# A change to a kernel

A Trainium2 kernel in raw Bass. Each change is traced through the code before it is run; then its result is given, and at the end why.

## The inputs

The reference program's inputs, by name, type and shape:

~~~text
x: float32 [3125, 256]
src: int32 [50000]
dst: int32 [50000]
edge_type_64: int32 [50000]
L0_gnn_fc1_w: float32 [256, 256]
L0_gnn_attn_l1: float32 [8, 32]
L0_gnn_attn_r1: float32 [8, 32]
L0_gnn_bias1: float32 [256]
L0_gnn_fc2_w: float32 [256, 256]
L0_gnn_attn_l2: float32 [1, 256]
L0_gnn_attn_r2: float32 [1, 256]
L0_gnn_bias2: float32 [256]
L0_gnn_wb0: float32 [256, 256]
L0_gnn_bb0: float32 [256]
L0_gnn_wb1: float32 [256, 512]
L0_gnn_bb1: float32 [256]
L1_gnn_query_emb: float32 [256]
L1_gnn_Wq: float32 [256, 256]
L1_gnn_bq: float32 [256]
L1_gnn_Wk: float32 [256, 256]
L1_gnn_bk: float32 [256]
L1_gnn_Wv: float32 [256, 256]
L1_gnn_bv: float32 [256]
L1_gnn_rel_w: float32 [64, 64]
L1_gnn_Wo: float32 [256, 256]
L1_gnn_bo: float32 [256]
L1_gnn_gamma: float32 [256]
L1_gnn_beta: float32 [256]
~~~

## The kernel

This version passes the check below. Parts that the changes do not touch are left out, as marked.

~~~python
import numpy as np
import concourse.bass as bass
from concourse import mybir
from contextlib import ExitStack
F32 = mybir.dt.float32
I32 = mybir.dt.int32
I16 = mybir.dt.int16
BF16 = mybir.dt.bfloat16
ALU = mybir.AluOpType
ACT = mybir.ActivationFunctionType
AX = mybir.AxisListType
P = 128
N, E, D, R = 3125, 50000, 256, 64
BLOCKS = -(-N // P)
NP = BLOCKS * P
TILES = -(-E // P)
TCH = -(-TILES // P)
GROUP = 8
SLOTS = 4
STEP = GROUP * SLOTS
ITEMS = -(-(TILES + BLOCKS - 1) // STEP) * STEP
GROUPS = ITEMS // GROUP
TURNS = ITEMS // STEP
ICH = -(-ITEMS // P)
LAST = ITEMS - (ICH - 1) * P
H1, H2, H3 = 8, 1, 4
UB = 5
PIECE = 23
ROW = 16
# ... lines 30 to 35 stand in the diff
AW = DEG + 1
EPS = 1e-5
class Count:
    def __init__(self, sem):
        self.sem, self.n, self.turn, self.per, self.at = sem, 0, None, 0, 0
    def enter(self, turn, per):
        self.turn, self.per, self.at = turn, per, self.n
    def leave(self, turns):
        assert self.n - self.at == self.per, (self.n - self.at, self.per)
        self.n = self.at + self.per * turns
        self.turn = None
    def add(self, k=1):
        self.n += k
    def value(self):
        return self.n if self.turn is None else self.turn * self.per + self.n
def graph_layers(nc, a, out):
    ctx = ExitStack()
    with ctx:
        def sb(name, shape, dt=F32):
            return ctx.enter_context(nc.sbuf_tensor(name, shape, dt))
        def sem(name):
            return ctx.enter_context(nc.semaphore(name))
# ... lines 58 to 63 left out
        row_names = ["dst", "block_dst", "src_low", "type"]
        sorted_d = dram("sorted_edges", (TILES * P, ROW), I32)
        rows_d = {k: dram("rows_" + k, (ITEMS, P), I16 if k == "dst" else BF16) for k in row_names}
        ident = sb("ident", [P, P])
        below = sb("below", [P, P])
        before_edge = sb("before_edge", [P, P])
        ones = sb("ones", [P, P])
        iota_free = sb("iota_free", [P, ITEMS])
        part_no = sb("part_no", [P, 1])
        minus_part_no = sb("minus_part_no", [P, 1])
        tile_no = sb("tile_no", [P, TCH])
        eps_col = sb("eps_col", [P, 1])
        src_i = sb("src_i", [P, ITEMS], I32)
        src_hi = sb("src_hi", [P, ITEMS])
        block_dst = sb("block_dst", [P, ITEMS])
        block_i = sb("block_i", [P, ITEMS], I32)
# ... lines 80 to 85 stand in the diff
        er_parts = sb("er_parts", [P, BLOCKS * 3 * H1], BF16)
        rel_parts = sb("rel_parts", [R, 3, R], BF16)
        query_parts = sb("query_parts", [P, 3, BLOCKS, D], BF16)
        scores = sb("scores", [P, ITEMS * H1])
        def by_item(heads):
            return scores[:, 0:ITEMS * heads].rearrange("p (h i) -> p i h", h=heads)
        rows = sb("rows", [P, SLOTS, GROUP, D])
# ... lines 93 to 96 left out
        row_slots = [rows[:, s] for s in range(SLOTS)] + [more_rows[:, s] for s in range(SLOTS)]
        index_slot = sb("index_slot", [P, 2 * SLOTS, GROUP], I32)
        w_a = sb("w_a", [P, 2, 3 * D])
        w_b = sb("w_b", [P, 2, D])
        w_el = sb("w_el", [P, 2, 2, H1])
        bias_row = sb("bias_row", [1, 3 * D])
        bias_parts = sb("bias_parts", [3, 3 * D], BF16)
        ones_parts = sb("ones_parts", [3, P], BF16)
        bias_all = sb("bias_all", [P, 2, D])
        rel_sb = sb("rel_sb", [R, R])
        bias1_col = sb("bias1_col", [P, 2])
# ... lines 108 to 119 left out
        ps = ctx.enter_context(nc.psum_tensor("ps", [P, 8, 512], F32))
# ... lines 121 to 126 left out
        item_f = v[5].rearrange("p (a i) -> p a i", a=4)
# ... lines 128 to 148 left out
        onehot = v[0].rearrange("p (s g d) -> p s g d", s=2, g=GROUP)
        weighted = v[1].rearrange("p (s g d) -> p s g d", s=2, g=GROUP)
# ... lines 151 to 181 left out
        phase = {k: sem("stage_done_" + k) for k in ["pe", "act", "dve", "sp"]}
# ... lines 183 to 192 left out
        node_act = sem("node_products_read_act")
        node_stored = [sem(f"node_rows_stored{j}") for j in range(UB)]
        variance = [sem(f"variance_made{k}") for k in range(2)]
# ... lines 196 to 202 stand in the diff
        bcast_in = [sem(f"item_rows_broadcast{s}") for s in range(2)]
        onehot_made = [sem(f"onehot_made{s}") for s in range(2)]
        score_mm = [sem(f"score_products_made{s}") for s in range(2)]
# ... lines 206 to 211 left out
        seg_small = sem("chunk_rows_made")
        seg_dve = sem("chunk_rows_used")
        seg_exp = sem("numerators_made")
# ... lines 215 to 221 stand in the diff
        def begin(eng, name, others):
            k = STAGES.index(name)
            for o in others:
                if k:
                    eng.wait_ge(phase[o], k)
# ... lines 227 to 257 left out
        def uses(n, s):
            return sum((GROUPS - 1 - s) // ring + 1 for ring in RINGS[0:n] if s < ring)
# ... lines 260 to 266 left out
        def _(sp):
            def end():
                sp.sem_inc(phase["sp"], 1)
# ... lines 270 to 280 left out
            after = a["dst"][1:E]
# ... lines 282 to 315 left out
            sp.dma_start(bias_all[:, 1, :], a["bb0"].broadcast_to([P, D])).then_inc(weights_in[0], 16)
# ... lines 317 to 324 left out
            def load_xt(stage_no):
                def go(t, j):
                    if not early(t, j, UB):
                        sp.wait_ge(node_mm, nth_block(t, j, stage_no, 1 - UB))
                    sp.dma_start(x_t[:, j], x_t_d[:, :, bass.ds((t * UB + j) * P, P)]).then_inc(x_loaded[j], 16)
                return go
            def load_x(t, j):
                if not early(t, j, UB):
                    sp.wait_ge(x_used, nth_block(t, j, 0, 1 - UB))
                sp.dma_start(x_n[:, j], a["x"][bass.ds((t * UB + j) * P, P), :]).then_inc(x_loaded[j], 16)
            def load_v(t, j):
                if not early(t, j, UB):
                    sp.wait_ge(x_used, nth_block(t, j, 1, 1 - UB))
                sp.dma_start(stage[:, j, 1], tab_v[bass.ds((t * UB + j) * P, P), :]).then_inc(x_loaded[j], 16)
            def store(stage_no, *tables):
                def go(t, j):
                    sp.wait_ge(node_act, nth_block(t, j, stage_no, 1))
                    for k, table in enumerate(tables):
                        sp.dma_start(table[bass.ds((t * UB + j) * P, P), :], stage[:, j, k]).then_inc(node_stored[j], 16)
# ... lines 344 to 348 left out
            for k, name in enumerate(["attn_l1", "attn_r1"]):
                sp.dma_start(attn[:, k, :], a[name].broadcast_to([P, D])).then_inc(weights_in[0], 16)
# ... lines 351 to 376 left out
            sp.dma_start(bias_all[:, 1, :], a["bb1"].broadcast_to([P, D])).then_inc(weights_in[1], 16)
            sp.dma_start(bias1_col[:], a["bias1"]).then_inc(weights_in[1], 16)
            for k, name in enumerate(["attn_l2", "attn_r2"]):
                sp.dma_start(attn[:, k, :], a[name].broadcast_to([P, D])).then_inc(weights_in[1], 16)
# ... lines 381 to 392 left out
            sp.dma_start(bias_all[:, 0, :], a["bias2"].broadcast_to([P, D])).then_inc(weights_in[2], 16)
# ... lines 394 to 408 left out
            for k, name in enumerate(["gamma", "beta"]):
                sp.dma_start(bias_all[:, k, :], a[name].broadcast_to([P, D])).then_inc(weights_in[3], 16)
            end()
            begin(sp, "final", ["dve", "pe", "act"])
# ... lines 413 to 415 left out
            def store_out(t, j):
                sp.wait_ge(out_made, nth_block(t, j, 0, 1))
                last = isinstance(t, int) and t * UB + j == BLOCKS - 1
                m = N - (BLOCKS - 1) * P if last else P
                sp.dma_start(out[bass.ds((t * UB + j) * P, m), :], stage[0:m, j, 0]).then_inc(node_stored[j], 16)
# ... lines 421 to 423 left out
        def _(pool):
            step = Count(pool_step)
            def did(ins):
                ins.then_inc(pool_step, 1)
                step.add()
                pool.wait_ge(pool_step, step.value())
            did(nc.gpsimd.memset(tiles_i[:, :, TCH - 1, :], 0))
            did(nc.gpsimd.memset(tiles_i[:, 1, TCH - 1, :], PAD_DST))
            did(nc.gpsimd.memset(next_i[:, TCH - 1, :], PAD_DST))
# ... lines 433 to 438 stand in the diff
            did(nc.gpsimd.memset(ident[:], 0.0))
            nc.gpsimd.affine_select(out=ident[:], in_=ident[:], compare_op=ALU.not_equal, fill=1.0, base=0,
                                    pattern=[[1, P]], channel_multiplier=-1)
            nc.gpsimd.affine_select(out=below[:], in_=ones[:], compare_op=ALU.is_gt, fill=0.0, base=0,
                                    pattern=[[1, P]], channel_multiplier=-1)
            nc.gpsimd.affine_select(out=before_edge[:], in_=ones[:], compare_op=ALU.is_gt, fill=0.0, base=0,
                                    pattern=[[-1, P]], channel_multiplier=1)
            nc.gpsimd.iota(iota_free[:], [[1, ITEMS]], base=0, channel_multiplier=0,
                           allow_small_or_imprecise_dtypes=True)
            nc.gpsimd.iota(part_no[:], [[0, 1]], base=0, channel_multiplier=1,
# ... lines 449 to 451 left out
            did(nc.gpsimd.tensor_scalar(minus_part_no[:], part_no[:], -1.0, None, ALU.mult))
            pool.sem_inc(consts, 1)
            pool.wait_ge(order_known, 1)
            unsorted = pool.value_load(order_flag[0:1, 0:1], min_val=0, max_val=1)
            with pool.If(unsorted != 0):
# ... lines 457 to 459 left out
                with nc.gpsimd.Fori(0, TILES) as t:
                    pool.wait_ge(sort_scattered, t * 16)
                    nc.gpsimd.tensor_copy(sort_record[:, 0:4], sort_cols[:, :, bass.ds(t, 1)]).then_inc(sort_copied, 1)
                    pool.wait_ge(sort_copied, t + 2)
                    pool.sem_inc(sort_ready, 1)
# ... lines 465 to 468 left out
                pool.sem_inc(sort_done, 1)
            def gathers(n, table, name):
                ring, turns, rest = RINGS[n], (GROUPS - 1) // RINGS[n], (GROUPS - 1) % RINGS[n] + 1
                pool.wait_ge(phase["sp"], STAGES.index(name) + 1)
                def indices(u, s):
                    for k in (s, s + 1):
                        pool.wait_ge(gathered[k], u * (16 * GROUP) + (uses(n, k) * 16 * GROUP))
                    nc.gpsimd.tensor_copy(
                        index_slot[:, s:s + 2].rearrange("p s g -> p (s g)"),
                        src_i[:, bass.ds(u * (ring * GROUP) + s * GROUP, 2 * GROUP)]).then_inc(pool_step, 1)
                def gather(u, s, ends):
                    if s % 2 == 0:
                        pool.wait_ge(pool_step, u * (ring // 2) + (s // 2 + 1 + step.n))
                    elif not ends:
                        indices(u + (s + 1) // ring, (s + 1) % ring)
                    pool.wait_ge(slot_used[s], u + (uses(n, s) + 1))
                    pool.sem_inc(slot_claimed, 1)
                    for g in range(GROUP):
                        nc.gpsimd.indirect_dma_start(
                            row_slots[s][:, g, :], None, table,
                            bass.IndirectOffsetOnAxis(ap=index_slot[:, s, g:g + 1], axis=0),
                        ).then_inc(gathered[s], 16)
                indices(0, 0)
                with nc.gpsimd.Fori(0, turns) as u:
                    for s in range(ring):
                        gather(u, s, False)
# ... lines 495 to 507 stand in the diff
        @block.tensor
        def _(pe):
            def end():
                pe.sem_inc(phase["pe"], 1)
            pe.wait_ge(consts, 2)
            pe.wait_ge(order_dve, 1)
            nc.tensor.matmul(ps[0:1, 7, 0:1], order_col[:, 0:1], ones[:, 0:1], start=True, stop=True).then_inc(order_pe, 1)
            pe.wait_ge(edge_dve, 1)
            nc.tensor.matmul(ps[:, 0, 0:TCH], below[:], tile_s[:, 4, :], start=True, stop=True)
            nc.tensor.matmul(ps[:, 1, 0:TCH], ones[:], tile_s[:, 4, :], start=True, stop=True).then_inc(edge_pe, 1)
            pe.wait_ge(edge_dve, 2)
            for k in range(5):
                for c in range(TCH):
                    lhs = tiles_f[:, k, c, :] if k < 3 else ones[:]
                    rhs = bsel[:, c, :] if k == 3 else sel[:, c, :]
                    last = nc.tensor.matmul(ps[:, k, 0:ITEMS], lhs, rhs, start=c == 0, stop=c == TCH - 1)
            last.then_inc(edge_pe, 1)
            pe.wait_ge(edge_dve, 3)
            for k in range(4):
                w = item_f[:, k, :] if k != 1 else block_dst[:]
# ... lines 528 to 533 stand in the diff
            begin(pe, "node1", ["dve", "act"])
            pe.wait_ge(weights_in[0], 5 * 16)
            pe.wait_ge(edge_dve, 5)
# ... lines 537 to 539 left out
            def terms(lhs, j):
                for k in range(2):
                    last = nc.tensor.matmul(ps[:, 3 + j, 256:272], lhs[:, j, k, :],
                                            w_el[:, k].rearrange("p a h -> p (a h)"), start=k == 0, stop=k == 1)
                return last
# ... lines 545 to 553 left out
            end()
            regs = [pe.alloc_register(f"pe_block{g}") for g in range(GROUP)]
            def blocks(u, s):
                pe.load(regs, block_i[0:1, bass.ds(u * STEP + s * GROUP, GROUP)])
                return [pe.snap(r, min_val=0, max_val=BLOCKS - 1) for r in regs]
            def gat_scores(layer, name, heads):
# ... lines 560 to 563 left out
                with nc.tensor.Fori(0, TURNS) as u:
                    for s in range(SLOTS):
                        bs = blocks(u, s)
                        pe.wait_ge(onehot_made[s % 2], nth(u, s) + (layer * HALF + 2))
                        pe.wait_ge(score_read[s % 2], nth(u, s) + (layer * HALF + 1))
                        for g in range(GROUP):
                            bank, at = s % 2 * 4 + g // 2, g % 2 * D
# ... lines 571 to 574 left out
                            last = nc.tensor.matmul(ps[:, bank, at + w:at + w + 3 * heads], onehot_t[:, s % 2, 1, e],
                                                    er_blocks[:, bass.ds(bs[g], 1), :].rearrange("p a x -> p (a x)"),
                                                    start=True, stop=True)
                        last.then_inc(score_mm[s % 2], 1)
# ... lines 579 to 581 left out
            def pair_scores(layer, name):
                begin(pe, name, ["dve", "act", "sp"])
                with nc.tensor.Fori(0, TURNS) as u:
                    for s in range(SLOTS):
                        bs = blocks(u, s)
                        pe.wait_ge(onehot_made[s % 2], nth(u, s) + (layer * HALF + 2))
                        for g in range(GROUP):
                            pe.wait_ge(pair_read, u * STEP + (s * GROUP + g + 1))
# ... lines 590 to 594 left out
                            for k in range(3):
                                last = nc.tensor.matmul(ps[:, g, D:D + R], onehot_t[0:R, s % 2, 0, e],
                                                        rel_parts[:, k, :], start=k == 0, stop=k == 2)
                            last.then_inc(pair_mm, 1)
                pe.wait_ge(pair_mm, ITEMS)
                end()
            def soft(n, name, heads, chunks):
# ... lines 602 to 604 left out
                for j in range(each):
                    last = nc.tensor.transpose(ps[0:m, j // 4, j % 4 * P:(j % 4 + 1) * P],
                                               scores[:, j:ITEMS * heads:each], ident[:])
                last.then_inc(seg_t, 1)
                pe.wait_ge(seg_dve, 3 * n + 1)
                for k in range(4):
                    last = nc.tensor.matmul(ps[0:1, 0, k * P:k * P + m], chunk_col[0:m, k:k + 1], ident[0:m, 0:m],
                                            start=True, stop=True)
                last.then_inc(seg_small, 1)
                pe.wait_ge(seg_dve, 3 * n + 2)
                for k in range(2):
                    last = nc.tensor.matmul(ps[0:m, 1, k:k + 1], chunk_row[:, 8 + k, 0:m], ones[0:1, 0:1],
                                            start=True, stop=True)
                last.then_inc(seg_small, 1)
                pe.wait_ge(seg_exp, n + 1)
                for j in range(each):
                    last = nc.tensor.transpose(ps[:, j // 4, j % 4 * m:(j % 4 + 1) * m],
                                               seg[1][0:m, j * P:(j + 1) * P], ident[0:m, 0:m])
                last.then_inc(seg_back, 1)
                pe.wait_ge(seg_back, n + 1)
                end()
            def sums(n, name, heads, width):
# ... lines 627 to 638 stand in the diff
                    pe.wait_ge(h_made, nth_block(t, j, before, 1))
                    for k in range(2):
                        last = nc.tensor.transpose(ps[:, 3 + j, k * P:(k + 1) * P], h_n[:, j, k * P:(k + 1) * P], ident[:])
                    last.then_inc(t_made, 1)
# ... lines 643 to 645 left out
            sums(0, "sum1", H1, AW)
            begin(pe, "node2", ["dve", "act"])
            pe.wait_ge(weights_in[1], 7 * 16)
            pe.wait_ge(edge_dve, 6)
            def node2_products(t, j):
                bank = product_bank(j)
# ... lines 652 to 654 left out
                for k in range(2):
                    nc.tensor.matmul(ps[:, bank, :], h_t[:, j, k, :], w_a[:, k, 0:2 * D], start=k == 0, stop=False)
                for k in range(2):
                    nc.tensor.matmul(ps[:, bank, D:2 * D], x_t[:, j, k, :], w_b[:, k, :], start=False, stop=k == 1)
# ... lines 659 to 668 left out
            def node3_products(t, j):
                pe.wait_ge(ht_copied, nth_block(t, j, 1, 1))
                products_free(t, j, 2)
                for at, w0, w1 in ((ps[:, product_bank(j), :], 0, 2 * D), (ps[:, 3 + j, D:2 * D], 2 * D, 3 * D)):
                    for k in range(2):
                        nc.tensor.matmul(at, h_t[:, j, k, :], w_a[:, k, w0:w1], start=k == 0, stop=False)
                    last = nc.tensor.matmul(at, ones_parts[:], bias_parts[:, w0:w1], start=False, stop=True)
                last.then_inc(node_mm, 1)
# ... lines 677 to 694 left out
        def _(act):
            step = Count(act_step)
            def did(ins):
                ins.then_inc(act_step, 1)
                step.add()
                act.wait_ge(act_step, step.value())
            def end():
                act.sem_inc(phase["act"], 1)
            def idle(name):
                begin(act, name, ["act"])
                end()
            idle("items")
            def copy_transposes(before, bias=None, func=ACT.Identity, keep=False):
                def go(t, j):
# ... lines 709 to 713 left out
                    if bias is None:
                        last = nc.scalar.copy(h_t[:, j], ps[:, 3 + j, 0:D].rearrange("p (k n) -> p k n", k=2))
                    else:
                        for k in range(2):
                            last = nc.scalar.activation(h_t[:, j, k], ps[:, 3 + j, k * P:(k + 1) * P], func,
                                                        bias=bias[:, k:k + 1])
                    last.then_inc(ht_copied, 1)
                return go
            def gat_copies(stage_no, heads):
                def go(t, j):
                    act.wait_ge(node_mm, nth_block(t, j, stage_no, 1))
                    act.wait_ge(node_stored[j], t * 16 + 16 * stage_no * BTURNS)
                    nc.scalar.copy(stage[:, j, 0, :], ps[:, product_bank(j), 0:D])
                    got = ps[:, 3 + j, 256:272].rearrange("p (a h) -> p a h", a=2)
                    el_v = el[:, 0:BLOCKS * heads].rearrange("p (b h) -> p b h", h=heads)
                    nc.scalar.copy(block_of(el_v, t, j), got[:, 0:1, 0:heads])
                    nc.scalar.copy(block_of(er, t, j)[:, :, 0:heads], got[:, 1:2, 0:heads]).then_inc(node_act, 1)
                return go
            def soft(n, name, heads, chunks):
                begin(act, name, ["dve", "pe"])
                each, m = ITEMS // chunks, heads * chunks
                act.wait_ge(seg_t, n + 1)
                for bank in range(-(-each // 4)):
                    k = min(4, each - 4 * bank) * P
                    last = nc.scalar.copy(seg[1][0:m, 4 * bank * P:4 * bank * P + k], ps[0:m, bank, 0:k])
                last.then_inc(seg_copied, 1)
# ... lines 740 to 743 left out
                for bank in range(-(-each // 4)):
                    k = min(4, each - 4 * bank)
                    last = nc.scalar.copy(view[:, 4 * bank:4 * bank + k],
# ... lines 747 to 752 stand in the diff
                    nc.scalar.activation(small[:, j, 16 * at + 8:16 * at + 9], small[:, j, 16 * at + 7:16 * at + 8],
                                         ACT.Sqrt, bias=eps_col[:]).then_inc(deviated[at], 1)
                return go
            begin(act, "node1", ["dve", "pe"])
            pipeline(nc.scalar.Fori, [(0, gat_copies(0, H1))])
            act.wait_ge(node_act, BLOCKS)
            end()
            begin(act, "score1", ["dve", "pe"])
            def onehots(u, s, first=False):
                z = s % 2
                act.wait_ge(bcast_in[z], nth(u, s) * 32 + 32)
                if not first:
                    act.wait_ge(score_mm[z], nth(u, s))
                did(nc.scalar.activation(onehot_t[:, z], bcast[:, z], ACT.Square, bias=minus_part_no[:]))
                nc.scalar.activation(onehot_t[:, z], onehot_t[:, z], ACT.Relu, scale=-1.0,
                                     bias=ones[:, 0:1]).then_inc(onehot_made[z], 1)
            for s in range(SLOTS):
                onehots(0, s, first=s < 2)
            with nc.scalar.Fori(0, TURNS - 1) as u:
                step.enter(u, SLOTS)
                for s in range(SLOTS):
                    onehots(u + 1, s)
                step.leave(TURNS - 1)
# ... lines 776 to 782 stand in the diff
            act.wait_ge(node_act, 2 * BLOCKS)
# ... lines 784 to 790 stand in the diff
            did(nc.scalar.mul(rel_sb[:], rel_sb[:], 0.2))
            def kv_copies(t, j):
                act.wait_ge(node_mm, nth_block(t, j, 2, 1))
                act.wait_ge(node_stored[j], t * 32 + 16 * 2 * BTURNS)
                nc.scalar.copy(stage[:, j, 0, :], ps[:, product_bank(j), D:2 * D])
                nc.scalar.copy(stage[:, j, 1, :], ps[:, 3 + j, D:2 * D]).then_inc(node_act, 1)
            pipeline(nc.scalar.Fori, [(0, deviation(0, 0)), (1, copy_transposes(1, query_col, keep=True)),
                                      (2, kv_copies)])
            act.wait_ge(node_act, 3 * BLOCKS)
# ... lines 800 to 806 stand in the diff
        def _(dve):
            step = Count(dve_step)
            vec = nc.vector
            def did(ins):
                ins.then_inc(dve_step, 1)
                step.add()
                dve.wait_ge(dve_step, step.value())
# ... lines 814 to 818 left out
            def end():
                dve.sem_inc(phase["dve"], 1)
            def signal(sem):
                dve.sem_inc(sem, 1)
# ... lines 823 to 891 left out
            did(vec.scalar_tensor_tensor(many, tile_no[:], float(TILES), many, ALU.is_lt, ALU.mult))
# ... lines 893 to 900 left out
            for c in range(TCH):
                did(vec.tensor_scalar(item_tmp, iota_free[:], start[:, c:c + 1], None, ALU.is_ge))
                did(vec.scalar_tensor_tensor(sel[:, c, :], iota_free[:], stop[:, c:c + 1], item_tmp,
                                             ALU.is_lt, ALU.mult))
                did(vec.scalar_tensor_tensor(bsel[:, c, :], iota_free[:], shift[:, c:c + 1], sel[:, c, :],
                                             ALU.add, ALU.mult))
            signal(edge_dve)
            dve.wait_ge(edge_pe, 2)
            tmp_i = item_tmp.bitcast(I32)
# ... lines 910 to 916 stand in the diff
            did(vec.tensor_scalar(block_dst[:], block_dst[:], -1.0, None, ALU.add))
            did(vec.tensor_scalar(tmp_i, src_i[:], 7, None, ALU.arith_shift_right))
            did(vec.tensor_copy(src_hi[:], tmp_i))
            did(vec.tensor_scalar(tmp_i, src_i[:], P - 1, None, ALU.bitwise_and))
# ... lines 921 to 926 stand in the diff
                did(vec.tensor_copy(rows_t[k][0:LAST, ICH - 1, :], ps[0:LAST, k, (ICH - 1) * P:ICH * P]))
            signal(edge_dve)
            end()
            def attention_columns(k, count, heads):
                dve.wait_ge(weights_in[k], 16 * count)
                for side in range(2):
                    did(vec.tensor_tensor(tmp_n[:, 0:2, :], w_a[:, :, 0:D],
                                          attn[:, side:side + 1, :].broadcast_to([P, 2, D]), ALU.mult))
                    did(vec.tensor_reduce(w_el[:, :, side, 0:heads],
                                          tmp_n[:, 0:2, :].rearrange("p k (h d) -> p k h d", h=heads), AX.X, ALU.add))
                signal(edge_dve)
            begin(dve, "node1", ["pe", "act", "sp"])
            attention_columns(0, 5, H1)
            def residual(stage_no):
                def go(t, j):
                    dve.wait_ge(node_act, nth_block(t, j, stage_no, 1))
                    vec.tensor_tensor(block_of(base, t, j), ps[:, product_bank(j), D:2 * D].unsqueeze(1),
# ... lines 944 to 947 left out
            end()
# ... lines 949 to 954 left out
            def onehots(layer, u, s):
                z = s % 2
                dve.wait_ge(bcast_in[z], nth(u, s) * 32 + 32 * (layer * HALF + 1))
                vec.tensor_scalar(onehot_t[:, z], bcast[:, z], part_no[:], None,
                                  ALU.is_equal).then_inc(onehot_made[z], 1)
            def gat_scores(layer, name, heads, own_onehots):
# ... lines 961 to 979 left out
                def turn(u, ends):
                    for s in range(SLOTS):
# ... lines 982 to 986 left out
                        then(vec.tensor_tensor(picked, got.rearrange("p i (b h) -> p i h b", h=heads),
                                               hi_onehot[:, z, :, 0:PICKS].unsqueeze(2).broadcast_to(
                                                   [P, GROUP, heads, PICKS]), ALU.mult))
# ... lines 990 to 995 left out
                        vec.tensor_reduce(by_item(heads)[:, bass.ds(u * STEP + s * GROUP, GROUP), :], picked,
                                          AX.X, ALU.add)
# ... lines 998 to 1008 left out
                did(vec.scalar_tensor_tensor(e, e, 0.2, e, ALU.mult, ALU.max))
                end()
# ... lines 1011 to 1017 stand in the diff
                def turn(u, ends):
                    for s in range(SLOTS):
                        z = s % 2
                        dve.wait_ge(gathered[s], u * (16 * GROUP) + ((uses(2, s) + 1) * 16 * GROUP))
                        for g in range(GROUP + 1):
                            if g < GROUP:
                                dve.wait_ge(pair_mm, u * STEP + (s * GROUP + g + 1))
                                key = product[:, z, g, 0:D].rearrange("p (h d) -> p h d", h=H3)
                                then(vec.tensor_tensor(key, rows[:, s, g, :].rearrange("p (h d) -> p h d", h=H3),
                                                       ps[:, g, D:D + R].unsqueeze(1).broadcast_to([P, H3, R]), ALU.add))
                            if g:
                                all_but(1 if g < GROUP else 0)
                                vec.tensor_tensor(product[:, z, g - 1, 0:D], product[:, z, g - 1, 0:D],
                                                  ps[:, g - 1, 0:D], ALU.mult).then_inc(pair_read, 1)
                        signal(slot_used[s])
                        if not (ends and s + 2 >= SLOTS):
                            onehots(layer, u + (s + 2) // SLOTS, (s + 2) % SLOTS)
                        dve.wait_ge(pair_read, u * STEP + (s + 2) * GROUP)
                        vec.tensor_reduce(by_item(H3)[:, bass.ds(u * STEP + s * GROUP, GROUP), :],
                                          product[:, z, :, 0:D].rearrange("p i (h d) -> p i h d", h=H3),
                                          AX.X, ALU.add)
# ... lines 1039 to 1045 left out
            def soft(n, name, heads, chunks, rows_before):
# ... lines 1047 to 1064 left out
                head_top, tail_top, head_dst, tail_dst, whole, joint, a0, b0, before, after, a1, b1 = (
                    chunk_row[:, k, 0:m] for k in range(12))
                did(vec.tensor_tensor(whole, head_dst, tail_dst, ALU.not_equal))
                did(vec.tensor_scalar(whole, whole, -BIG, None, ALU.mult))
                did(vec.tensor_tensor(joint[:, 1:m], head_dst[:, 1:m], tail_dst[:, 0:m - 1], ALU.not_equal))
                did(vec.tensor_scalar(joint[:, 1:m], joint[:, 1:m], -BIG, None, ALU.mult))
# ... lines 1071 to 1078 left out
                did(vec.tensor_tensor_scan(after[:, ::-1], a1[:, ::-1], b1[:, ::-1], -BIG, ALU.add, ALU.max))
# ... lines 1080 to 1082 left out
                for k in range(2):
                    did(vec.tensor_scalar(gap[:, 0:L], dst[:, 0:L], chunk_col[0:m, 2 + k:3 + k], -BIG,
                                          ALU.not_equal, ALU.mult))
                    did(vec.scalar_tensor_tensor(top[:, 0:L], gap[:, 0:L], chunk_col[0:m, k:k + 1], top[:, 0:L],
                                                 ALU.add, ALU.max))
# ... lines 1088 to 1146 stand in the diff
                did(vec.reciprocal(inv_sum[:, :, 0:heads], inv_sum[:, :, 0:heads]))
                did(vec.tensor_scalar(inv_deg, deg[:], 1.0, None, ALU.max))
                did(vec.reciprocal(inv_deg, inv_deg))
            def mean_rows(t, j, heads):
                did(vec.tensor_tensor(h_n[:, j].rearrange("p (h d) -> p h d", h=heads),
                                      block_of(acc, t, j)[:, 0, 0:D].rearrange("p (h d) -> p h d", h=heads),
                                      block_of(inv_sum, t, j)[:, 0, 0:heads].unsqueeze(2).broadcast_to(
                                          [P, heads, D // heads]), ALU.mult))
# ... lines 1155 to 1159 left out
            sums(0, "sum1", H1, AW, 0)
            begin(dve, "node2", ["pe", "act"])
            attention_columns(1, 7, H2)
            did(vec.tensor_copy(deg[:].unsqueeze(2), acc[:, :, DEG:AW]))
            inverses(H1)
            def node2_rows(t, j):
                slot_free(t, j, 0)
                mean_rows(t, j, H1)
                vec.scalar_tensor_tensor(h_n[:, j], block_of(base, t, j)[:, 0], inv_deg[:, bass.ds(t * UB + j, 1)],
                                         h_n[:, j], ALU.mult, ALU.add).then_inc(h_made, 1)
# ... lines 1170 to 1197 left out
            def query_copies(t, j, k):
                factor = float(R) ** -0.5
                got, rest = ps[:, product_bank(j), 0:D], tmp_n[:, j]
# ... lines 1201 to 1210 left out
            def node3_iteration(t, j):
# ... lines 1212 to 1237 left out
                if norm_too:
                    all_but(0 if edge else 1)
                    vec.tensor_scalar(h_n[:, jn], h_n[:, jn], small[:, jn, 6:7], inverse, ALU.subtract,
                                      ALU.mult).then_inc(h_made, 1)
# ... lines 1242 to 1265 left out
            def final_iteration(t, j):
# ... lines 1267 to 1273 left out
                def after(lag):
# ... lines 1275 to 1288 left out
                if rows_too:
                    after(2)
                    dve.wait_ge(x_loaded[j], (t + (3 * BTURNS + 1)) * 16)
                    vec.scalar_tensor_tensor(h_n[:, j], stage[:, j, 1, :], inv_deg[:, bass.ds(t * UB + j, 1)],
                                             h_n[:, j], ALU.mult, ALU.add).then_inc(h_made, 1)
# ... lines 1294 to 1320 left out
                if outer_too:
                    after(1)
                    dve.wait_ge(node_stored[jd], td * 16 + 16 * 4 * BTURNS)
                    vec.tensor_scalar(stage[:, jd, 0, :], tmp_n[:, jd], small[:, jd, 22:23], outer_inverse,
                                      ALU.subtract, ALU.mult).then_inc(out_made, 1)
# ... lines 1326 to 1366 left out
~~~

## The check

Each version is built for the chip and then run in the instruction-level simulator with its race detector on. The run must end, and the outputs must be finite and agree with the reference within bounds. A version can fail by a data race, a semaphore race, a deadlock, NaN or inf, wrong values, a read of memory that it has not written, or a refusal by the build. The simulator fills memory that was never written with NaN and refuses most reads of bytes that still belong to an earlier tile.

## Change 1, to the kernel above

~~~diff
--- before.py
+++ after.py
@@ -30,6 +30,8 @@
 RINGS = [2 * SLOTS, 2 * SLOTS, SLOTS, SLOTS]
 BTURNS = BLOCKS // UB
 PICKS = BLOCKS + 3
+CREDIT = GROUP + 1
+SUM_BANKS = 8
 BIG = 1.0e30
 PAD_DST = NP - 1
 DEG = D + H1
@@ -80,6 +82,8 @@
         el = sb("el", [P, BLOCKS * H1])
         er = sb("er", [P, BLOCKS, H1])
         deg = sb("deg", [P, BLOCKS])
+        count_col = sb("count_col", [P, 1])
+        count_i = sb("count_i", [1, BLOCKS], I32)
         acc = sb("acc", [P, BLOCKS, AW])
         base = sb("base", [P, BLOCKS, D])
         el_parts = sb("el_parts", [P, 3, BLOCKS * H1], BF16)
@@ -196,7 +200,6 @@
         deviated = [sem(f"deviation_made{k}") for k in range(2)]
         gathered = [sem(f"rows_gathered{s}") for s in range(2 * SLOTS)]
         slot_claimed = sem("rows_slot_claimed")
-        acc_cleared = sem("sums_cleared")
         parts_made = sem("attention_term_parts_made")
         stats_made = sem("row_statistics_made")
         slot_used = [sem(f"rows_used{s}") for s in range(2 * SLOTS)]
@@ -215,7 +218,8 @@
         seg_back = sem("numerators_transposed")
         weighted_made = sem("weighted_rows_made")
         sum_mm = sem("sums_made")
-        sum_added = sem("sums_added")
+        bank_free = sem("sum_banks_cleared")
+        sum_copied = sem("sums_copied")
         block = ctx.enter_context(nc.Block())
         STAGES = ["items", "node1", "score1", "soft1", "sum1", "node2", "score2", "soft2", "sum2",
                   "node3", "score3", "soft3", "sum3", "final"]
@@ -433,6 +437,7 @@
             pool.sem_inc(consts, 1)
             for credit in slot_used + onehot_made + score_read + sort_row_used:
                 pool.sem_inc(credit, 1)
+            pool.sem_inc(sum_mm, CREDIT)
             nc.gpsimd.memset(ones[:], 1.0)
             nc.gpsimd.memset(eps_col[:], EPS)
             nc.gpsimd.memset(ones_parts[:], 1.0)
@@ -495,13 +500,7 @@
                 for s in range(rest):
                     gather(turns, s, s + 1 == rest)
                 step.add(GROUPS // 2)
-            def clear_sums(name):
-                if name:
-                    pool.wait_ge(phase["dve"], STAGES.index(name) + 1)
-                nc.gpsimd.memset(acc[:], 0.0).then_inc(acc_cleared, 1)
-            clear_sums(None)
             gathers(0, tab_feat1, "node1")
-            clear_sums("node2")
             gathers(1, tab_feat2, "node2")
             gathers(2, tab_k, "node3")
             gathers(3, tab_v, "node3")
@@ -528,6 +527,7 @@
                 for c in range(ICH):
                     m = P if c < ICH - 1 else LAST
                     last = nc.tensor.transpose(ps[0:m, k, c * P:(c + 1) * P], w[:, c * P:c * P + m], ident[:])
+            last = nc.tensor.matmul(ps[0:1, 4, 0:P], count_col[:], ident[:], start=True, stop=True)
             last.then_inc(edge_pe, 1)
             pe.wait_ge(edge_pe, 3)
             end()
@@ -627,12 +627,14 @@
                 begin(pe, name, ["dve", "act"])
                 with nc.tensor.Fori(0, TURNS) as u:
                     for s in range(SLOTS):
+                        bs = blocks(u, s)
                         pe.wait_ge(weighted_made, u * SLOTS + (s + 1 + n * GROUPS))
                         for g in range(GROUP):
-                            pe.wait_ge(sum_added, u * STEP + (s * GROUP + g + 1 + n * (ITEMS + GROUP)))
-                            nc.tensor.matmul(ps[:, g, 0:width], onehot[:, s % 2, g, :], weighted[:, s % 2, g, 0:width],
-                                             start=True, stop=True).then_inc(sum_mm, 1)
-                pe.wait_ge(sum_mm, (n + 1) * ITEMS)
+                            pe.wait_ge(bank_free, bs[g] + (n * BLOCKS + 1))
+                            nc.tensor.matmul(ps[:, bass.ds(bs[g] % SUM_BANKS, 1), 0:width].rearrange("p a d -> p (a d)"),
+                                             onehot[:, s % 2, g, :], weighted[:, s % 2, g, 0:width],
+                                             start=False, stop=True, skip_group_check=True).then_inc(sum_mm, 1)
+                pe.wait_ge(sum_mm, (n + 1) * ITEMS + CREDIT)
                 end()
             def transposes(before):
                 def go(t, j):
@@ -747,6 +749,20 @@
                                           ps[:, bank, 0:k * m].rearrange("p (j m) -> p j m", j=k))
                 did(last)
                 end()
+            def sums(n, name, width):
+                begin(act, name, ["dve", "pe"])
+                def clear(bank):
+                    return nc.scalar.activation(ps[:, bank, 0:AW], ones[:, 0:1].broadcast_to([P, AW]), ACT.Copy, scale=0.0)
+                for bank in range(SUM_BANKS):
+                    clear(bank).then_inc(bank_free, 1)
+                for b in range(BLOCKS):
+                    last_item = act.value_load(count_i[0:1, b:b + 1], min_val=0, max_val=ITEMS)
+                    act.wait_ge(sum_mm, last_item + (n * ITEMS + CREDIT))
+                    nc.scalar.copy(acc[:, b, 0:width], ps[:, b % SUM_BANKS, 0:width]).then_inc(sum_copied, 1)
+                    act.wait_ge(sum_copied, n * BLOCKS + b + 1)
+                    if b + SUM_BANKS < BLOCKS:
+                        clear(b % SUM_BANKS).then_inc(bank_free, 1)
+                end()
             def deviation(before, at):
                 def go(t, j):
                     act.wait_ge(variance[at], nth_block(t, j, before, 1))
@@ -776,7 +792,7 @@
             act.wait_ge(onehot_made[1], HALF + 1)
             end()
             soft(0, "soft1", H1, P // H1)
-            idle("sum1")
+            sums(0, "sum1", AW)
             begin(act, "node2", ["dve", "pe"])
             act.wait_ge(weights_in[1], 7 * 16)
             pipeline(nc.scalar.Fori, [(0, copy_transposes(0, bias1_col, ACT.Relu)), (1, gat_copies(1, H2))])
@@ -784,7 +800,7 @@
             end()
             idle("score2")
             soft(1, "soft2", H2, ITEMS // 4)
-            idle("sum2")
+            sums(1, "sum2", D + H2)
             begin(act, "node3", ["dve", "pe"])
             act.wait_ge(weights_in[2], 9 * 16)
             did(nc.scalar.mul(query_col[:], query_col[:], 0.1))
@@ -800,7 +816,7 @@
             end()
             idle("score3")
             soft(2, "soft3", H3, P // H3)
-            idle("sum3")
+            sums(2, "sum3", D + H3)
             begin(act, "final", ["dve", "pe"])
             pipeline(nc.scalar.Fori, [(0, copy_transposes(2)), (2, deviation(1, 0)), (3, deviation(0, 1))])
         @block.vector
@@ -910,7 +926,12 @@
             did(vec.tensor_copy(src_i[:], ps[:, 0, 0:ITEMS]))
             did(vec.tensor_copy(item_f[:, 0, :], ps[:, 1, 0:ITEMS]))
             did(vec.tensor_copy(item_f[:, 3, :], ps[:, 2, 0:ITEMS]))
-            did(vec.tensor_copy(block_i[:], ps[:, 3, 0:ITEMS]))
+            last_block = float(BLOCKS - 1)
+            did(vec.tensor_scalar(item_f[:, 1, :], ps[:, 4, 0:ITEMS], -last_block, last_block, ALU.mult, ALU.add))
+            did(vec.tensor_tensor(item_f[:, 1, :], item_f[:, 1, :], ps[:, 3, 0:ITEMS], ALU.add))
+            did(vec.tensor_copy(block_i[:], item_f[:, 1, :]))
+            did(vec.tensor_scalar(item_f[:, 2, :], item_f[:, 1, :], part_no[:], None, ALU.is_le))
+            did(vec.tensor_reduce(count_col[:], item_f[:, 2, :], AX.X, ALU.add))
             did(vec.scalar_tensor_tensor(block_dst[:], ps[:, 3, 0:ITEMS], -float(P), item_f[:, 0, :],
                                          ALU.mult, ALU.add))
             did(vec.tensor_tensor(block_dst[:], block_dst[:], ps[:, 4, 0:ITEMS], ALU.add))
@@ -921,6 +942,7 @@
             did(vec.tensor_copy(item_f[:, 2, :], tmp_i))
             signal(edge_dve)
             dve.wait_ge(edge_pe, 3)
+            did(vec.tensor_copy(count_i[:], ps[0:1, 4, 0:BLOCKS]))
             for k in range(4):
                 did(vec.tensor_copy(rows_t[k][:, 0:ICH - 1, :],
                                     ps[:, k, 0:(ICH - 1) * P].rearrange("p (c e) -> p c e", e=P)))
@@ -1011,7 +1033,6 @@
             def pair_scores(layer, name):
                 begin(dve, name, ["pe", "act"])
                 split([rel_parts[:, k] for k in range(3)], rel_sb[:], rel_sb[:])
-                did(vec.memset(acc[:], 0.0))
                 dve.sem_inc(pair_read, GROUP)
                 onehots(layer, 0, 0)
                 onehots(layer, 0, 1)
@@ -1088,59 +1109,31 @@
                 did(vec.tensor_tensor(score[:, 0:L], score[:, 0:L], top[:, 0:L], ALU.subtract))
                 signal(seg_dve)
                 end()
-            regs = [dve.alloc_register(f"dve_block{g}") for g in range(GROUP)]
             def sums(n, name, heads, width, nth_pass):
                 begin(dve, name, ["pe", "act"])
-                ring, turns, rest = RINGS[nth_pass], (GROUPS - 1) // RINGS[nth_pass], (GROUPS - 1) % RINGS[nth_pass] + 1
+                ring, turns, rest = RINGS[nth_pass], GROUPS // RINGS[nth_pass], GROUPS % RINGS[nth_pass]
                 did(vec.memset(weighted[:, :, :, DEG:AW], 1.0))
-                if n < 2:
-                    dve.wait_ge(acc_cleared, n + 1)
-                dve.sem_inc(sum_added, GROUP)
-                def build(u, s, k, peeled=False):
-                    z, i = s % 2, k % 4 * 2
+                def build(u, s):
+                    z = s % 2
                     first = u * (ring * GROUP) + s * GROUP
-                    if k == 0:
-                        dve.wait_ge(gathered[s], u * (16 * GROUP) + ((uses(nth_pass, s) + 1) * 16 * GROUP))
-                        if not peeled:
-                            dve.wait_ge(sum_mm, u * (ring * GROUP) + (s * GROUP - GROUP + n * ITEMS))
-                    if k == 0:
-                        vec.tensor_copy(weighted[:, z, :, D:D + heads], by_item(heads)[:, bass.ds(first, GROUP), :])
-                    if k < 4:
-                        share = by_item(heads)[:, bass.ds(first + i, 2), :]
-                        done = vec.tensor_tensor(weighted[:, z, i:i + 2, 0:D].rearrange("p i (h d) -> p i h d", h=heads),
-                                                 row_slots[s][:, i:i + 2].rearrange("p i (h d) -> p i h d", h=heads),
-                                                 share.unsqueeze(3).broadcast_to([P, 2, heads, D // heads]), ALU.mult)
-                    else:
-                        done = vec.tensor_tensor(
-                            onehot[:, z, i:i + 2], iota_free[:, 0:P].unsqueeze(1).broadcast_to([P, 2, P]),
-                            block_dst[:, bass.ds(first + i, 2)].unsqueeze(2).broadcast_to([P, 2, P]), ALU.is_equal)
-                    if k == 7:
-                        done.then_inc(weighted_made, 1)
-                def add(u, s, then_build):
-                    dve.wait_ge(weighted_made, u * ring + (s + 1 + n * GROUPS))
-                    dve.sem_inc(slot_used[s], 1)
-                    after = (u + (s + 1) // ring, (s + 1) % ring)
-                    if then_build:
-                        for k in range(2):
-                            build(*after, k)
-                    dve.load(regs, block_i[0:1, bass.ds(u * (ring * GROUP) + s * GROUP, GROUP)])
-                    bs = [dve.snap(r, min_val=0, max_val=BLOCKS - 1) for r in regs]
-                    for g in range(GROUP):
-                        i = s * GROUP + g
-                        dve.wait_ge(sum_mm, u * (ring * GROUP) + (i + 1 + n * ITEMS))
-                        dve.wait_ge(sum_added, u * (ring * GROUP) + (i + GROUP + n * (ITEMS + GROUP)))
-                        to = acc[:, bass.ds(bs[g], 1), 0:width].rearrange("p a d -> p (a d)")
-                        vec.tensor_tensor(to, to, ps[:, g, 0:width], ALU.add).then_inc(sum_added, 1)
-                        if then_build and g < 6:
-                            build(*after, g + 2)
-                for k in range(8):
-                    build(0, 0, k, peeled=True)
+                    share = by_item(heads)[:, bass.ds(first, GROUP), :]
+                    dve.wait_ge(gathered[s], u * (16 * GROUP) + ((uses(nth_pass, s) + 1) * 16 * GROUP))
+                    dve.wait_ge(sum_mm, u * (ring * GROUP) + (s * GROUP - GROUP + n * ITEMS + CREDIT))
+                    vec.tensor_copy(weighted[:, z, :, D:D + heads], share)
+                    vec.tensor_tensor(weighted[:, z, :, 0:D].rearrange("p i (h d) -> p i h d", h=heads),
+                                      row_slots[s].rearrange("p i (h d) -> p i h d", h=heads),
+                                      share.unsqueeze(3).broadcast_to([P, GROUP, heads, D // heads]),
+                                      ALU.mult).then_inc(slot_used[s], 1)
+                    vec.tensor_tensor(
+                        onehot[:, z], iota_free[:, 0:P].unsqueeze(1).broadcast_to([P, GROUP, P]),
+                        block_dst[:, bass.ds(first, GROUP)].unsqueeze(2).broadcast_to([P, GROUP, P]),
+                        ALU.is_equal).then_inc(weighted_made, 1)
                 with vec.Fori(0, turns) as u:
                     for s in range(ring):
-                        add(u, s, True)
+                        build(u, s)
                 for s in range(rest):
-                    add(turns, s, s + 1 < rest)
-                dve.wait_ge(sum_added, (n + 1) * (ITEMS + GROUP))
+                    build(turns, s)
+                dve.wait_ge(weighted_made, (n + 1) * GROUPS)
                 end()
             def inverses(heads):
                 did(vec.tensor_scalar(inv_sum[:, :, 0:heads], acc[:, :, D:D + heads], 0.5, None, ALU.max))
~~~

### Trace

1. Hunks in order.
   - Constants `CREDIT = 9` and `SUM_BANKS = 8`.
   - SBUF tensors `count_col` [128,1] and `count_i` [1,25].
   - Semaphores `acc_cleared` and `sum_added` go; `bank_free` and `sum_copied` come.
   - Pool adds 9 to `sum_mm`.
   - Pool's clears of `acc` go, with their wait on `phase["dve"]`.
   - PE gains a count matmul into bank 4.
   - PE sums accumulate into bank `bs[g] % 8`.
   - ACT gains `sums`, replacing three `idle` calls.
   - DVE items: pad items get block 24, and the counts are made through `item_f` planes 1 and 2.
   - DVE copies `count_i`.
   - `pair_scores` loses its `acc` memset.
   - DVE `sums` only builds; it has no `add`.

2. Sizes. BLOCKS = 25, TILES = 391, TILES + 24 = 415, so ITEMS = 416, GROUPS = 52 and TURNS = 13. AW = 256 + 8 + 1 = 265 fp32, or 1060 bytes, inside a 2 KiB bank. The new SBUF tensors take about 100 bytes per partition.

3. Block of an item. The `k == 4` product is `ones` times `sel`: 1 for a real item, 0 for a pad. The new value is `-24*ps4 + 24 + ps3`, which is the block for a real item and 24 for a pad. Each instruction has one PSUM tensor input. Planes 1 and 2 of `item_f`: could something live be lost? PE later takes `block_dst` in place of plane 1. Plane 2 is rewritten by `vec.tensor_copy(item_f[:, 2, :], tmp_i)` after the reduce. The definition of `item_tmp` is left out, but plane 1 is dead once `count_col` is made, and `tmp_i` is next written only afterwards. `block_dst` of a pad is still 0 + 0 − 1 = −1, so its one-hot stays zero.

4. Counts. Partition p counts the items with block ≤ p. Every partition holds the same block row, since the left operand was `ones`. For p = 24 the count is 416, pads included. The matmul `count_col[:]`, `ident[:]` has K = 128, M = 1, N = 128 and puts the counts in `ps[0:1, 4, 0:P]`. Does it overwrite bank 4 before DVE has read it? PE runs it after `wait_ge(edge_dve, 3)`, and DVE's bank 4 reads use `did` before that signal. DVE reads the result after `edge_pe` 3, now attached to this last matmul. The Trainium skill's tensor engine page says matmuls complete in program order, so the transposes are covered. Integers up to 416 are exact.

5. Are blocks non-decreasing over items? `bsel` is (item + a shift per tile) × `sel`, so within a tile the block rises by one per item. Tiles follow sorted edges, and pads come last with 24. The lines that make `shift` are left out, but the item order is that of the passing kernel. Had pads kept block 0, the count for block 0 would have included them and ACT would have waited on late items; the 24 removes that.

6. `sum_mm` in DVE. Group G waits for `8G - 8 + 416n + 9` = 8G + 1 + 416n. With n = 0: G = 0 waits 1 and G = 1 waits 9, both met by the credit. G = 2 waits 17, so 8 matmuls: group 0, the previous user of z = 0, is finished. G = 51 waits 409, so 400 matmuls: groups 0 to 49. For n = 1, G = 0 waits 417 against 425 at the stage's start. The final PE wait is 425, 841 and 1257. Is the credit a semaphore race with PE? Pool adds it after its first `consts` increment and before the second. PE waits for `consts` 2 before anything, and DVE and ACT reach the stage behind PE's phase. The credit precedes every PE increment and every wait.

7. `bank_free`. Per pass ACT gives 8 increments and then 17 (b = 0 to 16), 25 in all. PE for block b waits b + 1 + 25n. Block 0 waits 1, the first clear. Block 8 waits 9, the clear after copying block 0. Block 24 waits 25, the clear of bank 0 after copying block 16. Pass 1 block 0 waits 26, which only pass 1's first clear can give. ACT is strict FIFO, so increment b + 1 means exactly that bank.

8. Deadlock question: PE at block 8 needs ACT's copy of block 0. ACT waits `count[0] + 9`, and those matmuls lie ahead of block 8 in PE order and need only groups already built. DVE may run into the same group, but within the stage its `weighted_made` depends on ACT only through PE's matmuls of groups at least two back. With a whole group straddling blocks 7 and 8, PE has already issued the items of blocks 0 to 7 one by one, each with its own increment. No cycle forms.

9. PSUM collisions. ACT copies bank b % 8 only after all items with block ≤ b. PE can then write only banks of blocks b + 1 to b + 7, which are other banks, until the clear. The clear follows `act.wait_ge(sum_copied, n * BLOCKS + b + 1)`, so same-engine read and write are ordered. DVE touches no PSUM in `sums`. The initial clears wait for `phase` of dve and pe, and ACT's own soft stage ends with `did(last)`.

10. Written bits. The matmuls use `start=False`. After the soft transposes some columns of a bank have the bit set and others clear. The Trainium skill's PSUM page says ACT writes change no bits and that 0 is the only seed safe either way. First item: either 0 + x, or x overwrites, then the bit is set. Later items add. No `start=True` matmul runs in this stage, so no other group clears bits. The clear writes columns 0:265 as `Copy` of ones × 0.0, finite and fp32, and covers every `width` (265, 257, 260).

11. Reads of `acc`. ACT writes `acc[:, b, 0:width]` for all 25 blocks and waits for each. DVE's node2 begins with ["pe", "act"] and reads columns 0:D, D:D+heads and, in pass 0, DEG:AW; all are written. So the removed memsets leave no unwritten bytes in the printed reads. DVE's earlier reads of `acc` end before ACT's next pass through `phase["dve"]`.

12. The removed Pool wait: `gathers(1)` previously stood behind DVE's end of node2. It still has `phase["sp"]` and `slot_used`. Could slots in `more_rows` overlap scratch that DVE still uses? Its definition is left out. `gathers(0)` already ran with only the SP wait after node1, and the late DVE work in node2 of the same kind is `residual`, writing `base`. The printed lines show no overlap.

13. Gather ring. `slot_used[s]` now rides on the multiply that reads the rows, one per group. Ring 8: turns 6, rest 4, so 52. Ring 4: turns 13, rest 0, so 52. `gathered[s]` waits for (u + uses + 1) × 128, as before. `weighted_made` is on the last of three in-order DVE instructions, giving 52 per pass, and PE waits 4u + s + 1 + 52n.

14. Operands. The DVE multiply has free dimensions 8, heads, D/heads: the former pattern with 8 in place of 2. All inputs start at partition 0. PE's bank index and wait use `bs[g]`, from registers loaded before use and snapped. ACT makes 75 `value_load` calls. Whether the builder takes the `%` expression and that many registers is not shown; PE already snaps 8 values per slot over several stages, which points to reuse.

15. Weighing. No fault was found in ordering, counts or values. The riskiest access is the `start=False` matmul into a bank that ACT has just cleared. It is closed by `pe.wait_ge(bank_free, bs[g] + (n * BLOCKS + 1))` together with the zero seed. What remains is build risk from dynamic banks and registers, and aliases in the left-out lines. The forecast is that the version passes.

Verdict before the run: it passes the check (chance of passing: 79 in 100).

### Result

The version was refused by the build.

~~~text
loaded_wait: it waits on a semaphore against a value that is loaded from memory and that nothing bounds; a chip waits for ever on a negative one: load it with value_load(min_val=, max_val=), which asserts them, or wait against max(value, 0): ['PE_tmp_2978', 'PE_tmp_2990', 'PE_tmp_3002', 'PE_tmp_3014', 'PE_tmp_3026', 'PE_tmp_3038', 'PE_tmp_3050', 'PE_tmp_3062', 'PE_tmp_3100', 'PE_tmp_3112', 'PE_tmp_3124', 'PE_tmp_3136', 'PE_tmp_3148', 'PE_
~~~

## Trying a fix

The message says that waits compare a semaphore with a value that is loaded from memory and that nothing bounds. The names it lists before it is cut all begin with `PE_tmp_`. In the PE `sums`, `blocks(u, s)` reads `block_i` with `pe.load` and only annotates the registers through `pe.snap(r, min_val=0, max_val=BLOCKS - 1)`. The new line `pe.wait_ge(bank_free, bs[g] + (n * BLOCKS + 1))` makes such a value a wait target; elsewhere in the printed code it only selects an address. With n = 0 a loaded -2 would give -1. A repair must supply an asserted range at the load. The other printed loaded wait, on `sum_mm` in the ACT `sums`, already uses bounded `value_load`. Changing the load in the PE `sums` alone leaves the score stages' address-only values untouched.

~~~diff
--- before.py
+++ after.py
@@ -628,9 +628,10 @@
                 with nc.tensor.Fori(0, TURNS) as u:
                     for s in range(SLOTS):
-                        bs = blocks(u, s)
                         pe.wait_ge(weighted_made, u * SLOTS + (s + 1 + n * GROUPS))
                         for g in range(GROUP):
-                            pe.wait_ge(bank_free, bs[g] + (n * BLOCKS + 1))
-                            nc.tensor.matmul(ps[:, bass.ds(bs[g] % SUM_BANKS, 1), 0:width].rearrange("p a d -> p (a d)"),
+                            b = pe.value_load(block_i[0:1, bass.ds(u * STEP + (s * GROUP + g), 1)],
+                                              min_val=0, max_val=BLOCKS - 1)
+                            pe.wait_ge(bank_free, b + (n * BLOCKS + 1))
+                            nc.tensor.matmul(ps[:, bass.ds(b % SUM_BANKS, 1), 0:width].rearrange("p a d -> p (a d)"),
                                              onehot[:, s % 2, g, :], weighted[:, s % 2, g, 0:width],
                                              start=False, stop=True, skip_group_check=True).then_inc(sum_mm, 1)
~~~

Each item's block now comes from a load that asserts 0 to 24, so every `bank_free` target lies between 1 and 75. Item order, bank numbers and matmul counts stay the same. The new risks are `value_load` with a loop-dependent column and 96 such loads on PE; loading one item at a time keeps few values live. ACT's 75 loads drew no visible complaint. A fault in left-out aliases could still have been hidden. Chance of passing: 77 in 100.

The patched version passed the check.

The run confirms that a bounded `value_load` in the PE `sums` satisfies the build and that the check then passes; nothing was run on a chip. It also shows that 96 such loads on PE, with a loop-dependent column, and ACT's 75 are accepted. The patch cures the fault for the check, adds no wait, and keeps the whole change, giving up only the grouped load of eight blocks in this stage. The try said that a repair must supply an asserted range at the load; the message also allows a wait against `max(value, 0)`, which was not run. By step 3 the blocks already lie between 0 and 24, so the patch adds the bound and leaves the thresholds as they were. The build refused no other wait of the patched version.

## Why change 1 failed

The rule comes from the message: a semaphore wait may not compare against a value loaded from memory that nothing bounds, and the limits given to `snap` after a plain `pe.load` do not count as that bound. Before the change, the printed uses of the loaded blocks were `bass.ds` indices, and the printed waits of PE used loop counters and constants, so the rule had nothing to refuse there.

On a chip. The build refuses this version, so no program exists and nothing reaches a chip.

The trace in hindsight. Step 7 tested only the numbers of `pe.wait_ge(bank_free, bs[g] + ...)` (1, 9, 25, 26), and took for granted that a loaded register may serve as a threshold. Step 14 came nearest, but asked only about `%` and register count. It leaned on "PE already snaps 8 values per slot", although the printed uses of those snaps fed `bass.ds` indices and no wait. Step 15 then rested the riskiest access on that same wait, and its build risks (dynamic banks, registers, aliases) did not include an unbounded threshold. The printed change has two forms side by side: `act.value_load(count_i..., min_val=0, max_val=ITEMS)` for ACT's wait, and plain `pe.load` plus `snap` for PE's. That contrast called for asking what enforces the PE value.

Step 9 also left one order unexamined: ACT's copy after its own clear. Where a block has an item, PE's matmul waits on `bank_free` and ACT waits on `sum_mm`, which orders the two. A block with no item lacks that chain. From block 1 on, ACT's wait on `sum_copied` for an earlier copy, issued after the clear, still stands between them; for block 0 no such wait does. The patched version leaves this as it was and passed; an empty block 0 is not shown to have been run.

To carry over. When a change turns a register loaded from memory from an address index into a semaphore threshold, check that something keeps the threshold from being negative: the limits of `value_load`, or, as the message says, a wait against `max(value, 0)`. Limits on `snap` after a plain `load` did not satisfy this build.
